# A change to a kernel

A Trainium2 kernel in raw Bass. Each change is traced through the code before it is run; then its result is given, and at the end why.

## The inputs

The reference program's inputs, by name, type and shape:

~~~text
L0_attn_hidden_states: float32 [4, 512, 256]
L0_attn_in_proj_w: float32 [1344, 256]
L0_attn_conv_w: float32 [768, 4]
L0_attn_conv_b: float32 [768]
L0_attn_dt_bias: float32 [64]
L0_attn_A_log: float32 [64]
L0_attn_D: float32 [64]
L0_attn_norm_w: float32 [512]
L0_attn_out_proj_w: float32 [256, 512]
L0_ffn_w_gate_up: float32 [2048, 256]
L0_ffn_w_proj: float32 [256, 1024]
~~~

## The kernel

This version passes the check below. Parts that the changes do not touch are left out, as marked.

~~~python
from contextlib import ExitStack
import numpy as np
import concourse.bass as bass
from concourse import mybir
F32 = mybir.dt.float32
F16 = mybir.dt.float16
BF16 = mybir.dt.bfloat16
ALU = mybir.AluOpType
ACT = mybir.ActivationFunctionType
P = 128
BATCH, SEQ, DM = 4, 512, 256
TPB = SEQ // P
TILES = BATCH * TPB
DIN, HEADS, STATE, TAPS = 512, 64, 128, 4
HD = DIN // HEADS
CONV = DIN + 2 * STATE
NCH = CONV // P
CB, CC = NCH - 2, NCH - 1
PROJ = DIN + CONV + HEADS
KT = DM // P
HID = 4 * DM
HALVES = HID // 512
HT = HID // P
GROUP = 64
EPS = 1e-5
EPS32 = float(np.finfo(np.float32).eps)
SIZES = [64, 32, 16, 8, 4, 2, 1]
LV = len(SIZES)
NSEG = LV + 1
SEG_END, SEG_START = LV - 1, LV
E_ALL, E_ONE = NSEG, NSEG + 1
ROUNDS = (NSEG + 2) // 2
XS2 = 2.0 ** 11
HS2 = 2.0 ** 10
_e = np.linspace(0.0, 1.0, 20001)[1:]
_z = _e / (2.0 + _e)
LOG1P = [float(c) for c in np.polynomial.polynomial.Polynomial.fit(_z * _z, np.log1p(_e) / _z, 5).convert().coef]
NQ = KT * 2 * HALVES + HT // 2
QR = 4
ITEMS = [[("level", l) for l in range(LV)] + [("off", 0)] * (i > 0) + [("state", 0)] * (i < TPB - 1)
         for i in range(TPB)]
FLAT = [(i, kind, l) for i in range(TPB) for kind, l in ITEMS[i]]
POOL_PRE = {1, 4}
N_ITEMS = len(FLAT)
def is_pre(kind, l):
    return kind == "state" or (kind == "level" and l < LV - 1)
def on_pool(kind, l):
    return kind == "level" and l in POOL_PRE
FIRST_OF = [sum(len(x) for x in ITEMS[:i]) for i in range(TPB + 1)]
PRE_AT = [sum(is_pre(k, l) for _, k, l in FLAT[:n]) for n in range(N_ITEMS + 1)]
PREP_AT = [sum(is_pre(k, l) and on_pool(k, l) for _, k, l in FLAT[:n]) for n in range(N_ITEMS + 1)]
PREV_AT = [PRE_AT[n] - PREP_AT[n] for n in range(N_ITEMS + 1)]
POST_AT = [sum(k != "state" for _, k, _ in FLAT[:n]) for n in range(N_ITEMS + 1)]
ST_AT = [sum(k == "state" for _, k, _ in FLAT[:n]) for n in range(N_ITEMS + 1)]
ITEM_OF_PRE = [n for n in range(N_ITEMS) if is_pre(FLAT[n][1], FLAT[n][2])]
N_PREP, N_PREV, N_POST, N_ST = PREP_AT[-1], PREV_AT[-1], POST_AT[-1], ST_AT[-1]
XR, TR = 4, 5
TURN_H, DOWN = 1, 2
GATE_UP = 3
GATE_Y, TURN_Y, MAMBA = 0, 4, 5
SIDE = 5
CB_NEXT = 6
DT_STEPS = 12
def user_before(n, ring, uses):
    if n >= ring:
        return 0, n - ring
    return 1, max(m for m in range(uses) if m % ring == n % ring)
def constants():
    k = np.arange(P)[:, None]
    r = np.arange(P)[None, :]
    seg, blk = [], []
# ... lines 72 to 79 left out
N_CONST = P * (1 + NSEG + 1 + LV)
def build(nc, x_in, wi_in, wo_in, wf_in, cw_in, cb_in, dtb_in, alog_in, d_in, nw_in, const_in, out):
    with ExitStack() as ctx:
        def sb(name, shape, dt=F32):
            return ctx.enter_context(nc.sbuf_tensor(name, shape, dt))
        def sem(name):
            return ctx.enter_context(nc.semaphore(name))
        bank = [ctx.enter_context(nc.psum_tensor(f"bank{i}", [P, 512], F32)) for i in range(8)]
        GB, UB = bank[0], bank[1]
        SCAN = [bank[2], bank[3]]
        TB = [bank[4], bank[5]]
        MB, OB = bank[6], bank[7]
# ... lines 92 to 104 left out
        def segm(k):
            return cst[:, P * (1 + k):P * (2 + k)]
# ... lines 107 to 176 left out
        def heads(ap):
            return ap.rearrange("p (h q) -> p h q", q=HD)
        def decay(t4, k):
            e = expo[:, t4, k, :] if isinstance(t4, int) else \
                expo[:, bass.ds(t4, 1), k, :].rearrange("p o h -> p (o h)")
            return spread(e)
        def at_expo(bb, k, n):
            e = expo[:, 0:TPB] if isinstance(bb, int) and bb % 2 == 0 else \
                expo[:, TPB:2 * TPB] if isinstance(bb, int) else expo[:, bass.ds((bb % 2) * TPB, TPB)]
            return e[:, :, k:k + n, :].rearrange("p i k h -> p k i h")
        def spread(ap):
            return ap.unsqueeze(2).to_broadcast([P, HEADS, HD])
        def at_tile(buf, t):
            return buf[:, t, :] if isinstance(t, int) else buf[:, bass.ds(t, 1), :].rearrange("p o n -> p (o n)")
        def at_tiles(buf, t, n):
            return buf[:, t:t + n, :] if isinstance(t, int) else buf[:, bass.ds(t, n), :]
        def tokens(buf, k, t, n):
            return buf[:, k, t:t + n] if isinstance(t, int) else buf[:, k, bass.ds(t, n)]
# ... lines 195 to 197 left out
            def bcast(v):
                return v.rearrange("(o n) -> o n", o=1).to_broadcast([P, HEADS])
# ... lines 200 to 220 left out
        def _(pe):
            mm = nc.tensor.matmul
            def front_a(bb):
                pe.wait_ge(s["ln_xn"], bb * TPB + TPB)
                for k in range(KT):
                    for i in range(TPB):
                        last = nc.tensor.transpose(TB[k][:, P * i:P * (i + 1)], xn[:, i, P * k:P * (k + 1)], ident)
                    last.then_inc(s["xnT_ps"], 1)
            def front_dt(bb):
                pe.wait_ge(s["xnT_sb"], bb * KT + KT)
                for i in range(TPB):
                    for k in range(KT):
                        last = mm(MB[:, HEADS * i:HEADS * (i + 1)], xnT[:, k, P * i:P * (i + 1)],
                                  wi[:, k, DIN + CONV:PROJ], start=k == 0, stop=k == KT - 1)
                last.then_inc(s["dt_ps"], 1)
            def front_gate(bb, i):
                if i >= 2:
                    pe.wait_ge(s["gate_silu"], bb * TPB + i - 1)
                for k in range(KT):
                    last = mm(bank[i % 2][:], xnT[:, k, P * i:P * (i + 1)], wi[:, k, 0:DIN],
                              start=k == 0, stop=k == KT - 1)
                last.then_inc(s["gate_ps"], 1)
            def channels(bb, c):
                if 2 <= c < CB:
                    pe.wait_ge(s["conv_d"], bb * NCH + c - 1)
                for k in range(KT):
                    last = mm(bank[c % 2][:], wi[:, k, DIN + P * c:DIN + P * (c + 1)], xnT[:, k, :],
                              start=k == 0, stop=k == KT - 1)
                last.then_inc(s["conv_ps"], 1)
            def back_x(bb, i):
                if i >= 2:
                    pe.wait_ge(s["xnat_sb"], bb * TPB + i - 1)
                for c in range(NCH - 2):
                    last = nc.tensor.transpose(TB[i % 2][:, P * c:P * (c + 1)], xcT[:, c, P * i:P * (i + 1)], ident)
                last.then_inc(s["xnat_ps"], 1)
            def back_b(bb):
                pe.wait_ge(s["xnat_sb"], bb * TPB + TPB - 1)
                for i in range(TPB):
                    last = nc.tensor.transpose(TB[0][:, P * i:P * (i + 1)], xcT[:, CB, P * i:P * (i + 1)], ident)
                last.then_inc(s["bnat_ps"], 1)
            def exponents(bb, rounds):
                da = da_all[:].rearrange("p i h -> p (i h)")
                for r in rounds:
                    if r >= 2:
                        pe.wait_ge(s["seg_exp"], bb * ROUNDS + r - 1)
                    for k in range(2 * r, min(2 * r + 2, NSEG + 1)):
                        n = TPB * HEADS * (k - 2 * r)
                        last = mm(TB[r % 2][:, n:n + TPB * HEADS], segm(k) if k < NSEG else ones, da,
                                  start=True, stop=True)
                    last.then_inc(s["seg_ps"], 1)
            def prepare(b, i):
                mm(OB[:, 0:P], xcT[:, CB, P * i:P * (i + 1)], xcT[:, CC, P * i:P * (i + 1)], start=True, stop=True)\
                    .then_inc(s["g_ps"], 1)
            def gate_up(b, i, q):
                if q == 1:
                    pe.wait_ge(s["ffn_h"], b * 2 * TPB + 2 * i + 1)
                for part, (dst, c0) in enumerate(((GB, 0), (UB, HALVES))):
                    n = 0
                    for half in (xhi, xlo):
                        for k in range(KT):
                            last = mm(dst[:], tokens(half, k, (b % 2) * SEQ + P * i, P), wq[:, 2 * HALVES * k + c0 + q, :],
                                      start=n == 0, stop=n == 2 * KT - 1)
                            n += 1
                last.then_inc(s["gu_ps"], 1)
            def scan_item(b, n, first):
                i, kind, l = FLAT[n]
                back, m = user_before(n, 2, N_ITEMS)
# ... lines 288 to 309 left out
                else:
                    lhs = bnat[:, i, :]
                mm(SCAN[n % 2][:], lhs, rhs, start=True, stop=True).then_inc(s["item_ps"], 1)
            def turn_h(t):
                pe.wait_ge(s["h_norm"], t + 1)
                for g in range(2):
                    for j in range(4):
                        c = 4 * g + j
                        last = nc.tensor.transpose(TB[g][:, P * j:P * (j + 1)], hn[:, P * c:P * (c + 1)], ident)
                    last.then_inc(s["hT_ps"], 1)
            def ffn_down(t):
                n = 0
                for g in range(2):
                    pe.wait_ge(s["hlo_sb"], 2 * t + g + 1)
                    for c in range(4 * g, 4 * g + 4):
                        for half in (hhiT, hloT):
                            last = mm(OB[:, 0:DM], half[:, P * c:P * (c + 1)],
                                      wq[:, KT * 2 * HALVES + c // 2, DM * (c % 2):DM * (c % 2 + 1)],
                                      start=n == 0, stop=n == 2 * HT - 1)
                            n += 1
                last.then_inc(s["ffn_ps"], 1)
            def turn_y(t):
                pe.wait_ge(s["hg_sb"], t + 1)
                for c in range(DIN // P):
                    last = nc.tensor.transpose(TB[0][:, P * c:P * (c + 1)], hg[:, P * c:P * (c + 1)], ident)
                last.then_inc(s["hgT_ps"], 1)
            def mamba_down(t):
                pe.wait_ge(s["hgT_sb"], t + 1)
                for c in range(DIN // P):
                    last = mm(MB[:, 0:DM], hgT[:, P * c:P * (c + 1)], wo[:, c, :], start=c == 0, stop=c == DIN // P - 1)
                last.then_inc(s["mamba_ps"], 1)
            def side(bb, i, j, first):
                if i == 0 and j == 0:
                    front_a(bb)
                if i == 0 and j == 1:
                    if not first:
                        pe.wait_ge(s["mamba_out"], (bb - 1) * TPB)
                    front_dt(bb)
                if i > 0 and j == 0:
                    pe.wait_ge(s["ffn_h"], ((bb - 1) * TPB + i) * 2 + 2)
                if i == 1 and j < 2:
                    front_gate(bb, 2 * j)
                    front_gate(bb, 2 * j + 1)
                if i == 1 and j == 2:
                    pe.wait_ge(s["dt_step"], (bb + 1) * DT_STEPS)
                    exponents(bb, range(2))
                if i == 1 and j == 3:
                    exponents(bb, range(2, ROUNDS))
                if i == 2:
                    channels(bb, j)
                if i == 3 and j < 2:
                    channels(bb, CB + j)
                if i == 3 and j == 2:
                    back_x(bb, 0)
                    back_x(bb, 1)
                if i == 3 and j == 3:
                    back_x(bb, 2)
                    back_x(bb, 3)
                    back_b(bb)
            def sequence(b, first, more):
                for i in range(TPB):
                    t = b * TPB + i
                    lo, hi = FIRST_OF[i], FIRST_OF[i + 1]
                    tail = i > 0 or not first
                    if i == 0:
                        pe.wait_ge(s["conv_d"], b * NCH + NCH)
                    elif i == 2 and more:
                        pe.wait_ge(s["gate_silu"], (b + 1) * TPB + TPB)
                    elif i == 3 and more:
                        pe.wait_ge(s["conv_d"], (b + 1) * NCH + NCH - 2)
                    else:
                        pe.wait_ge(s["ffn_h"], t * 2)
                    gate_up(b, i, 0)
                    for n in range(lo, hi):
                        scan_item(b, n, first)
                        if n == lo + TURN_H and tail:
                            if i == 0:
                                pe.wait_ge(s["bnat_sb"], b + 1)
                            elif i == 1 and more:
                                pe.wait_ge(s["xlo_sb"], (b + 2) * KT)
                            elif i == 2 and more:
                                pe.wait_ge(s["seg_exp"], (b + 2) * ROUNDS)
                            turn_h(t - 1)
                        if n == lo + DOWN and tail:
                            pe.wait_ge(s["g_masked"], t + 1)
                            ffn_down(t - 1)
                        if n == lo + GATE_UP:
                            gate_up(b, i, 1)
                        if n == lo + TURN_Y and tail:
                            turn_y(t - 1)
                        if n == lo + MAMBA and tail:
                            if i == 1 and more:
                                pe.wait_ge(s["dt_raw"], b + 2)
                            elif i > 1 or not first:
                                pe.wait_ge(s["mamba_out"], t - 1)
                            mamba_down(t - 1)
                        if more and n >= lo + SIDE and n - lo - SIDE < 3:
                            side(b + 1, i, n - lo - SIDE, first)
                        if n == lo + CB_NEXT and i < TPB - 1:
                            if tail:
                                pe.wait_ge(s["ffn_out"], t)
                            else:
                                pe.wait_ge(s["g_masked"], 1)
                            prepare(b, i + 1)
                    if more:
                        side(b + 1, i, 3, first)
                if more:
                    pe.wait_ge(s["ffn_out"], (b + 1) * TPB - 1)
                    pe.wait_ge(s["conv_out"], (b + 2) * NCH)
                    prepare(b + 1, 0)
            pe.wait_ge(s["const_in"], 16)
            pe.wait_ge(s["wi_in"], 16)
            front_a(0)
            front_dt(0)
            for i in range(TPB):
                front_gate(0, i)
            pe.wait_ge(s["gate_silu"], TPB)
            for c in range(NCH):
                if c == CB:
                    pe.wait_ge(s["conv_d"], NCH - 2)
                channels(0, c)
            pe.wait_ge(s["xlo_sb"], KT)
            pe.wait_ge(s["conv_out"], NCH - 2)
            for i in range(TPB):
                back_x(0, i)
            pe.wait_ge(s["conv_out"], NCH - 1)
            back_b(0)
            pe.wait_ge(s["groups_set"], 3)
# ... lines 438 to 445 left out
            pe.wait_ge(s["bnat_sb"], 1)
            pe.wait_ge(s["dt_step"], DT_STEPS)
            exponents(0, range(ROUNDS))
            pe.wait_ge(s["seg_exp"], ROUNDS)
            pe.wait_ge(s["conv_out"], NCH)
            prepare(0, 0)
            pe.wait_ge(s["q_done"], NQ)
# ... lines 453 to 460 left out
            turn_y(TILES - 1)
            pe.wait_ge(s["mamba_out"], TILES - 1)
            mamba_down(TILES - 1)
        @block.scalar
        def _(act):
            def run(out_ap, in_ap, func, name, **kw):
                nc.scalar.activation(out_ap, in_ap, func, **kw).then_inc(s[name], 1)
            def front_a(bb):
                for k in range(KT):
                    act.wait_ge(s["xnT_ps"], bb * KT + k + 1)
                    run(xnT[:, k, :], TB[k][:], ACT.Copy, "xnT_sb")
                    run(tokens(xhi, k, (bb % 2) * SEQ, SEQ), TB[k][:], ACT.Copy, "xhi_sb", scale=XS2)
            def front_dt(bb):
                act.wait_ge(s["dt_neg"], bb + 1)
                run(dexp[:], dneg[:], ACT.Exp, "dt_exp")
            def front_gate(bb, i):
                act.wait_ge(s["gate_ps"], bb * TPB + i + 1)
                run(at_tile(sgate, (bb % 2) * TPB + i), bank[i % 2][:], ACT.Silu, "gate_silu")
            def taps(bb, c):
                act.wait_ge(s["conv_ps"], bb * NCH + c + 1)
                if c >= 2:
                    act.wait_ge(s["conv_out"], bb * NCH + c - 1)
                run(ca[:, c % 2, :], bank[c % 2][:], ACT.Identity, "conv_a",
                    scale=convw[:, c, 3:4], bias=convb[:, c:c + 1])
                run(cb[:, c % 2, 1:SEQ], bank[c % 2][:, 0:SEQ - 1], ACT.Copy, "conv_b", scale=convw[:, c, 2:3])
            def conv_silu(bb, c):
                act.wait_ge(s["conv_e"], bb * NCH + c + 1)
                run(xcT[:, c, :], ca[:, c % 2, :], ACT.Silu, "conv_out")
            def back_x(bb, i):
                act.wait_ge(s["xnat_ps"], bb * TPB + i + 1)
                run(xnat[:, i, :], TB[i % 2][:], ACT.Copy, "xnat_sb")
            def back_b(bb):
                act.wait_ge(s["bnat_ps"], bb + 1)
                run(bnat[:].rearrange("p i n -> p (i n)"), TB[0][:], ACT.Copy, "bnat_sb")
            def exponents(bb, rounds):
                for r in rounds:
                    n = min(2, NSEG + 1 - 2 * r)
                    act.wait_ge(s["seg_ps"], bb * ROUNDS + r + 1)
                    run(at_expo(bb, 2 * r, n), TB[r % 2][:, 0:n * TPB * HEADS].rearrange(
                        "p (k i h) -> p k i h", i=TPB, h=HEADS), ACT.Exp, "seg_exp")
                if r == 1:
                    run(at_expo(bb, E_ONE, 1), da_all[:].unsqueeze(1), ACT.Exp, "one_exp")
            def half(b, i, q):
                t = b * TPB + i
                act.wait_ge(s["gu_ps"], t * 2 + q + 1)
                run(tf[:, q, :], GB[:], ACT.Silu, "ffn_silu", scale=1.0 / XS2)
            def norm_h(b, i):
                t = b * TPB + i
                act.wait_ge(s["ffn_h"], t * 2 + 2)
                run(hn, h, ACT.Square, "h_sumsq", accum_out=hss[:])
                act.wait_ge(s["h_sumsq"], t + 1)
                k = XS2 / HS2
                run(hv[:], hss[:], ACT.Copy, "h_var", scale=k * k / HID / XS2 ** 2, bias=EPS32 * k * k)
            def scale_h(b, i):
                t = b * TPB + i
                act.wait_ge(s["h_rstd"], t + 1)
                run(hn, h, ACT.Copy, "h_norm", scale=hr[:])
            def split_h(t):
                for g in range(2):
                    act.wait_ge(s["hT_ps"], t * 2 + g + 1)
                    run(hhiT[:, 512 * g:512 * (g + 1)], TB[g][:], ACT.Copy, "hhi_sb")
            def norm_y(t):
                act.wait_ge(s["hg_sb"], t + 1)
                run(hgT[:], hg[:], ACT.Square, "hg_sumsq", accum_out=hgss[:])
                act.wait_ge(s["hg_sumsq"], t + 1)
                run(hgv[:], hgss[:], ACT.Copy, "hg_var", scale=1.0 / DIN, bias=EPS)
            def ffn_out(t, i, behind):
                act.wait_ge(s["ffn_ps"], t + 1)
                if behind:
                    act.wait_ge(s["out_ready"], t - 1)
                run(fout[:, i % 2, :], OB[:, 0:DM], ACT.Silu, "ffn_out", scale=1.0 / HS2)
            def turn_y(t):
                act.wait_ge(s["hgT_ps"], t + 1)
                run(hgT[:], TB[0][:], ACT.Copy, "hgT_sb")
            def side(bb, i, j):
                if i == 0 and j == 0:
                    front_a(bb)
                if i == 0 and j == 2:
                    front_dt(bb)
                if i == 1 and j < 2:
                    front_gate(bb, 2 * j)
                    front_gate(bb, 2 * j + 1)
                if i == 1 and j == 2:
                    exponents(bb, range(2))
                if i == 1 and j == 3:
                    exponents(bb, range(2, ROUNDS))
                if i == 2:
                    taps(bb, j)
                    if j > 0:
                        conv_silu(bb, j - 1)
                    if j == 3:
                        conv_silu(bb, j)
                if i == 3 and j < 2:
                    taps(bb, CB + j)
                if i == 3 and j == 2:
                    conv_silu(bb, CB)
                    act.wait_ge(s["item_ps"], bb * N_ITEMS)
                    conv_silu(bb, CC)
                    act.wait_ge(s["y_init"], bb * TPB)
                    back_x(bb, 0)
                    back_x(bb, 1)
                if i == 3 and j == 3:
                    back_x(bb, 2)
                    back_x(bb, 3)
                    back_b(bb)
            def sequence(b, first, more):
                for i in range(TPB):
                    t = b * TPB + i
                    tail = i > 0 or not first
                    half(b, i, 0)
                    if tail:
                        split_h(t - 1)
                    half(b, i, 1)
                    if tail:
                        ffn_out(t - 1, i - 1, i > 2 or not first)
                        norm_y(t - 1)
                        turn_y(t - 1)
                    for j in range(4):
                        if more:
                            side(b + 1, i, j)
                        if j == 1:
                            norm_h(b, i)
                        if j == 2:
                            scale_h(b, i)
            act.wait_ge(s["small_in"], 16 * 6)
            run(aneg[:], aneg[:], ACT.Exp, "aexp")
            front_a(0)
# ... lines 588 to 598 left out
            with act.Fori(0, NQ // QR) as r:
                act.wait_ge(s["wf_in"], r * 16 + 16)
                for j in range(QR):
                    run(at_tile(wq, r * QR + j), wstage[:, j, :], ACT.Copy, "q_cast")
                    run(wabs[:, j, :], wstage[:, j, :], ACT.Abs, "q_abs")
                act.wait_ge(s["q_sum"], r * QR + QR)
            exponents(0, range(2))
            exponents(0, range(2, ROUNDS))
# ... lines 607 to 615 left out
        def _(pool):
            tt = nc.gpsimd.tensor_tensor
            def rsqrt(v, r, n_var, n_rstd, count):
                pool.wait_ge(s[n_var], count)
                tt(r, v, mhalf[:, 0:v.shape[1]], ALU.pow).then_inc(s[n_rstd], 1)
            def front_a(bb):
                rsqrt(vareps[:], rstd[:], "ln_vareps", "ln_rstd", bb + 1)
            def conv_add(bb, c):
                pool.wait_ge(s["conv_d"], bb * NCH + c + 1)
                tt(ca[:, c % 2, 1:SEQ], ca[:, c % 2, 1:SEQ], cb[:, c % 2, 1:SEQ], ALU.add).then_inc(s["conv_e"], 1)
            def pre(b, n, first):
                i, kind, l = FLAT[n]
                m = PRE_AT[n]
                if l == min(POOL_PRE):
                    pool.wait_ge(s["xdt_sb"], b * TPB + i + 1)
                    pool.wait_ge(s["seg_exp"], (b + 1) * ROUNDS)
                back, before = user_before(m, XR, N_PREV + N_PREP)
                if back == 0 or not first:
                    pool.wait_ge(s["item_ps"], (b - back) * N_ITEMS + ITEM_OF_PRE[before] + 1)
                tt(heads(src[:, m % XR, :]), heads(xdt[:, i % 2, :]), decay((b % 2) * TPB + i, l),
                   ALU.mult).then_inc(s["pre_p"], 1)
            def start_y(b, i):
                t = b * TPB + i
                pool.wait_ge(s["coef_sb"], t + 1)
                pool.wait_ge(s["xnat_sb"], t + 1)
                tt(heads(yacc[:, i % 2, :]), heads(xnat[:, i, :]), spread(coef[:, i % 2, :]),
                   ALU.mult).then_inc(s["y_init"], 1)
            def gate_y(t, i, gates):
                tt(hg[:], yacc[:, i % 2, :], at_tile(sgate, gates), ALU.mult).then_inc(s["hg_sb"], 1)
            def norm_y(t, i):
                rsqrt(hgv[:], hgr[:, i % 2:i % 2 + 1], "hg_var", "hg_rstd", t + 1)
            def join(t, i):
                pool.wait_ge(s["mamba_out"], t + 1)
                tt(at_tile(xall, t), at_tile(xall, t), fout[:, i % 2, :], ALU.add).then_inc(s["out_ready"], 1)
            def side(bb, i, j):
                if i == 2:
                    conv_add(bb, j)
                if i == 3 and j < 2:
                    conv_add(bb, CB + j)
            def sequence(b, first, more):
                for i in range(TPB):
                    t = b * TPB + i
                    lo, hi = FIRST_OF[i], FIRST_OF[i + 1]
                    tail = i > 0 or not first
                    pres = [n for n in range(lo, hi) if is_pre(*FLAT[n][1:]) and on_pool(*FLAT[n][1:])]
                    pre(b, pres.pop(0), first)
                    start_y(b, i)
                    for n in range(lo, hi):
                        kind = FLAT[n][1]
                        if pres and pres[0] <= n + 2:
                            pre(b, pres.pop(0), first)
                        if kind == "state":
                            if i > 0:
                                pool.wait_ge(s["item_ps"], b * N_ITEMS + n)
                                tt(heads(state[:]), heads(state[:]), decay((b % 2) * TPB + i, E_ALL),
                                   ALU.mult).then_inc(s["state_decay"], 1)
                        else:
                            r = POST_AT[n]
                            pool.wait_ge(s["post"], b * N_POST + r + 1)
                            if n == lo:
                                pool.wait_ge(s["y_init"], t + 1)
                            else:
                                pool.wait_ge(s["y_add"], b * N_POST + r)
                            tt(yacc[:, i % 2, :], yacc[:, i % 2, :], res[:, r % TR, :], ALU.add)\
                                .then_inc(s["y_add"], 1)
                        if n == lo + GATE_Y and tail:
                            gate_y(t - 1, i - 1, (b % 2) * TPB + i - 1 if i > 0 else ((b + 1) % 2) * TPB + TPB - 1)
                        if n == lo + TURN_Y and tail:
                            norm_y(t - 1, i - 1)
                        if n == lo + MAMBA + 2 and tail:
                            join(t - 1, i - 1)
                        if n == lo + 1 and i == 0 and more:
                            front_a(b + 1)
                        if more and n >= lo + SIDE and n - lo - SIDE < 3:
                            side(b + 1, i, n - lo - SIDE)
                        if n == lo + SIDE + 1:
                            rsqrt(hv[:], hr[:], "h_var", "h_rstd", t + 1)
                    if more:
                        side(b + 1, i, 3)
                    pool.wait_ge(s["y_add"], b * N_POST + POST_AT[hi])
            nc.gpsimd.memset(mhalf[:], -0.5).then_inc(s["mhalf_set"], 1)
            pool.wait_ge(s["mhalf_set"], 1)
            front_a(0)
            for c in range(NCH):
                conv_add(0, c)
            with pool.Fori(0, NQ // QR) as r:
                for j in range(QR):
                    c = r * QR + j
# ... lines 704 to 716 left out
        def _(dve):
            v = nc.vector
            stt = v.scalar_tensor_tensor
            def front_stats(bb):
                for i in range(TPB):
                    v.bn_stats(stats[:, i, :], at_tile(xall, bb * TPB + i)).then_inc(s["ln_stats"], 1)
            def front_var(bb):
                dve.wait_ge(s["ln_stats"], bb * TPB + TPB)
                step = [0]
                def chain(ins):
                    step[0] += 1
                    ins.then_inc(s["ln_step"], 1)
                    dve.wait_ge(s["ln_step"], bb * 6 + step[0])
                mean, gap, spread_ = meanvar[:, :, 0], meanvar[:, :, 1], meanvar[:, :, 2]
                chain(v.tensor_tensor(mean, stats[:, :, 1], stats[:, :, 4], ALU.add))
                chain(v.tensor_scalar(mean, mean, 0.5, None, ALU.mult))
                chain(v.tensor_tensor(gap, stats[:, :, 1], stats[:, :, 4], ALU.subtract))
                chain(v.tensor_tensor(gap, gap, gap, ALU.mult))
                chain(v.tensor_tensor(spread_, stats[:, :, 2], stats[:, :, 5], ALU.add))
                chain(stt(spread_, gap, DM / 4.0, spread_, ALU.mult, ALU.add))
                v.tensor_scalar(vareps[:], spread_, 1.0 / DM, EPS, ALU.mult, ALU.add).then_inc(s["ln_vareps"], 1)
            def front_xn(bb):
                dve.wait_ge(s["ln_rstd"], bb + 1)
                for i in range(TPB):
                    v.tensor_scalar(xn[:, i, :], at_tile(xall, bb * TPB + i), meanvar[:, i, 0:1], rstd[:, i:i + 1],
                                    ALU.subtract, ALU.mult).then_inc(s["ln_xn"], 1)
            def front_xlo(bb):
                for k in range(KT):
                    dve.wait_ge(s["xhi_sb"], bb * KT + k + 1)
                    stt(tokens(xlo, k, (bb % 2) * SEQ, SEQ), TB[k][:], XS2, tokens(xhi, k, (bb % 2) * SEQ, SEQ),
                        ALU.mult, ALU.subtract).then_inc(s["xlo_sb"], 1)
            def front_dt(bb):
                dve.wait_ge(s["dt_ps"], bb + 1)
                v.tensor_tensor(dtraw[:], MB[:, 0:TPB * HEADS].rearrange("p (i h) -> p i h", h=HEADS),
                                dtb[:].unsqueeze(1).to_broadcast([P, TPB, HEADS]), ALU.add).then_inc(s["dt_raw"], 1)
                dve.wait_ge(s["dt_raw"], bb + 1)
                stt(dneg[:], dtraw[:], -1.0, dtraw[:], ALU.mult, ALU.min).then_inc(s["dt_neg"], 1)
            def dt_steps(bb, k0, k1):
                dt = at_tiles(dt_all, (bb % 2) * TPB, TPB)
                steps = [
                    lambda: v.tensor_scalar(dden[:], dexp[:], 2.0, None, ALU.add),
                    lambda: v.reciprocal(dden[:], dden[:]),
                    lambda: v.tensor_tensor(dz[:], dexp[:], dden[:], ALU.mult),
                    lambda: v.tensor_tensor(dw[:], dz[:], dz[:], ALU.mult),
                    lambda: v.tensor_scalar(dacc[:], dw[:], LOG1P[5], None, ALU.mult),
                    lambda: stt(dacc[:], dacc[:], LOG1P[4], dw[:], ALU.add, ALU.mult),
                    lambda: stt(dacc[:], dacc[:], LOG1P[3], dw[:], ALU.add, ALU.mult),
                    lambda: stt(dacc[:], dacc[:], LOG1P[2], dw[:], ALU.add, ALU.mult),
                    lambda: stt(dacc[:], dacc[:], LOG1P[1], dw[:], ALU.add, ALU.mult),
                    lambda: stt(dacc[:], dacc[:], LOG1P[0], dz[:], ALU.add, ALU.mult),
                    lambda: stt(dt, dtraw[:], 0.0, dacc[:], ALU.max, ALU.add),
                    lambda: v.tensor_tensor(da_all[:], dt, aneg[:].unsqueeze(1).to_broadcast([P, TPB, HEADS]),
                                            ALU.mult),
                ]
                for k in range(k0, k1):
                    if k == 0:
                        dve.wait_ge(s["dt_exp"], bb + 1)
                    else:
                        dve.wait_ge(s["dt_step"], bb * DT_STEPS + k)
                    steps[k]().then_inc(s["dt_step"], 1)
            def conv_taps(bb, c):
                dve.wait_ge(s["conv_b"], bb * NCH + c + 1)
                for j, (tap, name) in enumerate(((1, "conv_c"), (0, "conv_d"))):
                    sh = TAPS - 1 - tap
                    stt(ca[:, c % 2, sh:SEQ], bank[c % 2][:, 0:SEQ - sh], convw[:, c, tap:tap + 1],
                        ca[:, c % 2, sh:SEQ], ALU.mult, ALU.add).then_inc(s[name], 1)
                    if j == 0:
                        dve.wait_ge(s["conv_c"], bb * NCH + c + 1)
            def prepare(b, i):
                t = b * TPB + i
                dve.wait_ge(s["xnat_sb"], t + 1)
                v.tensor_tensor(heads(xdt[:, i % 2, :]), heads(xnat[:, i, :]), spread(at_tile(dt_all, (b % 2) * TPB + i)),
                                ALU.mult).then_inc(s["xdt_sb"], 1)
                dve.wait_ge(s["g_ps"], t + 1)
                stt(gjunk[:], OB[:, 0:P], 1.0, ident, ALU.mult, ALU.mult,
                    accum_out=gdiag[:, i % 2:i % 2 + 1]).then_inc(s["g_diag"], 1)
                v.tensor_tensor(gmask[:, i % 2, :, :], OB[:, 0:P].unsqueeze(1).to_broadcast([P, LV, P]), blkm,
                                ALU.mult).then_inc(s["g_masked"], 1)
                dve.wait_ge(s["g_diag"], t + 1)
                stt(coef[:, i % 2, :], at_tile(dt_all, (b % 2) * TPB + i), gdiag[:, i % 2:i % 2 + 1], dskip[:],
                    ALU.mult, ALU.add).then_inc(s["coef_sb"], 1)
            def pre(b, n, first):
                i, kind, l = FLAT[n]
                m = PRE_AT[n]
                e = SEG_END if kind == "state" else l
                back, before = user_before(m, XR, N_PREV + N_PREP)
                if back == 0 or not first:
                    dve.wait_ge(s["item_ps"], (b - back) * N_ITEMS + ITEM_OF_PRE[before] + 1)
                v.tensor_tensor(heads(src[:, m % XR, :]), heads(xdt[:, i % 2, :]), decay((b % 2) * TPB + i, e),
                                ALU.mult).then_inc(s["pre_v"], 1)
            def half(b, i, q):
                t = b * TPB + i
                dve.wait_ge(s["ffn_silu"], t * 2 + q + 1)
                v.tensor_tensor(h[:, 512 * q:512 * (q + 1)], tf[:, q, :], UB[:], ALU.mult).then_inc(s["ffn_h"], 1)
            def split_h(t):
                for g in range(2):
                    dve.wait_ge(s["hhi_sb"], t * 2 + g + 1)
                    v.tensor_tensor(hloT[:, 512 * g:512 * (g + 1)], TB[g][:], hhiT[:, 512 * g:512 * (g + 1)],
                                    ALU.subtract).then_inc(s["hlo_sb"], 1)
            def mamba_out(t, i):
                dve.wait_ge(s["hg_rstd"], t + 1)
                dve.wait_ge(s["ffn_out"], t + 1)
                dve.wait_ge(s["mamba_ps"], t + 1)
                stt(fout[:, i % 2, :], MB[:, 0:DM], hgr[:, i % 2:i % 2 + 1], fout[:, i % 2, :],
                    ALU.mult, ALU.mult).then_inc(s["mamba_out"], 1)
            def side(bb, i, j):
                if i == 0 and j == 0:
                    front_xlo(bb)
                if i == 0 and j == 2:
                    front_dt(bb)
                if i == 2:
                    conv_taps(bb, j)
                if i == 3 and j < 2:
                    conv_taps(bb, CB + j)
            def sequence(b, first, more):
                for i in range(TPB):
                    t = b * TPB + i
                    lo, hi = FIRST_OF[i], FIRST_OF[i + 1]
                    tail = i > 0 or not first
                    pres = [n for n in range(lo, hi) if is_pre(*FLAT[n][1:]) and not on_pool(*FLAT[n][1:])]
                    dve.wait_ge(s["xdt_sb"], t + 1)
                    if i == 0:
                        dve.wait_ge(s["seg_exp"], (b + 1) * ROUNDS)
                        dve.wait_ge(s["one_exp"], b + 1)
                    while pres and pres[0] <= lo + 2:
                        pre(b, pres.pop(0), first)
                    if more and i == 0:
                        front_stats(b + 1)
                    if tail:
                        dve.wait_ge(s["h_norm"], t)
                    half(b, i, 0)
                    for n in range(lo, hi):
                        kind, l = FLAT[n][1:]
                        if pres and pres[0] <= n + 2:
                            pre(b, pres.pop(0), first)
                        dve.wait_ge(s["item_ps"], b * N_ITEMS + n + 1)
                        if kind == "state" and i == 0:
                            v.tensor_copy(state[:], SCAN[n % 2][:]).then_inc(s["state_new"], 1)
                        elif kind == "state":
                            dve.wait_ge(s["state_decay"], b * (N_ST - 1) + i)
                            v.tensor_tensor(state[:], SCAN[n % 2][:], state[:], ALU.add).then_inc(s["state_new"], 1)
                        else:
                            e = SEG_START if kind == "off" else (E_ONE if l == LV - 1 else l)
                            r = POST_AT[n]
                            back, before = user_before(r, TR, N_POST)
                            if back == 0 or not first:
                                dve.wait_ge(s["y_add"], (b - back) * N_POST + before + 1)
                            v.tensor_tensor(heads(res[:, r % TR, :]), heads(SCAN[n % 2][:]),
                                            decay((b % 2) * TPB + i, e), ALU.mult).then_inc(s["post"], 1)
                        if n == lo + TURN_H and tail:
                            split_h(t - 1)
                        if n == lo and i == 0 and more:
                            front_var(b + 1)
                        if n == lo + GATE_UP:
                            half(b, i, 1)
                        if n == lo + GATE_UP and i == 0 and more:
                            front_xn(b + 1)
                        if more and n >= lo + SIDE and n - lo - SIDE < 3:
                            side(b + 1, i, n - lo - SIDE)
                        if n == lo + MAMBA + 1 and tail:
                            mamba_out(t - 1, i - 1)
                        if more and i == 1 and n < lo + 5:
                            dt_steps(b + 1, 2 + 2 * (n - lo), 4 + 2 * (n - lo))
                        if n == lo + CB_NEXT and i < TPB - 1:
                            prepare(b, i + 1)
                    if more:
                        side(b + 1, i, 3)
                    if more and i == 0:
                        dt_steps(b + 1, 0, 2)
                if more:
                    prepare(b + 1, 0)
            dve.wait_ge(s["x0_in"], 16)
            front_stats(0)
            front_var(0)
            front_xn(0)
            front_xlo(0)
# ... lines 893 to 906 left out
            def quant_rest(c, j):
                dve.wait_ge(s["q_hat"], c + 1)
                v.tensor_tensor(wpos[:, j, :], wpos[:, j, :], at_tile(wq, c), ALU.subtract).then_inc(s["q_diff"], 1)
                dve.wait_ge(s["q_diff"], c + 1)
                v.tensor_tensor(at_tile(wq, c), at_tile(wq, c), wpos[:, j, :], ALU.add).then_inc(s["q_done"], 1)
            def quant_signs(c, j):
                dve.wait_ge(s["q_sum"], c + 1)
                v.tensor_scalar(wscale[:, j, :], SCAN[j % 2][:], 1.0 / GROUP, 1e-8, ALU.mult, ALU.max)\
                    .then_inc(s["q_scale"], 1)
                dve.wait_ge(s["q_scale"], c + 1)
                stt(wpos[:, j, :], wscale[:, j, :], above, at_tile(wq, c), ALU.mult, ALU.is_lt)\
                    .then_inc(s["q_pos"], 1)
                stt(wneg[:, j, :], wscale[:, j, :], -above, at_tile(wq, c), ALU.mult, ALU.is_gt)\
                    .then_inc(s["q_neg"], 1)
# ... lines 921 to 939 left out
def kernel(**inputs):
# ... lines 941 to 961 left out
    for name, v in arrays.items():
        v = np.ascontiguousarray(v)
        maps[f"in_{name}"] = v
        aps.append(nc.dram_tensor(f"in_{name}", v.shape, mybir.dt.from_np(v.dtype), kind="ExternalInput").ap())
    o = nc.dram_tensor("out_0", (BATCH * SEQ, DM), F32, kind="ExternalOutput").ap()
# ... lines 967 to 970 left out
~~~

## The check

Each version is built for the chip and then run in the instruction-level simulator with its race detector on. The run must end, and the outputs must be finite and agree with the reference within bounds. A version can fail by a data race, a semaphore race, a deadlock, NaN or inf, wrong values, a read of memory that it has not written, or a refusal by the build. The simulator fills memory that was never written with NaN and refuses most reads of bytes that still belong to an earlier tile.

## Change 1, to the kernel above

~~~diff
--- before.py
+++ after.py
@@ -30,6 +30,7 @@
 SEG_END, SEG_START = LV - 1, LV
 E_ALL, E_ONE = NSEG, NSEG + 1
 ROUNDS = (NSEG + 2) // 2
+DECAYS = range(2), range(2, ROUNDS)
 XS2 = 2.0 ** 11
 HS2 = 2.0 ** 10
 _e = np.linspace(0.0, 1.0, 20001)[1:]
@@ -55,11 +56,17 @@
 ITEM_OF_PRE = [n for n in range(N_ITEMS) if is_pre(FLAT[n][1], FLAT[n][2])]
 N_PREP, N_PREV, N_POST, N_ST = PREP_AT[-1], PREV_AT[-1], POST_AT[-1], ST_AT[-1]
 XR, TR = 4, 5
-TURN_H, DOWN = 1, 2
-GATE_UP = 3
-GATE_Y, TURN_Y, MAMBA = 0, 4, 5
-SIDE = 5
-CB_NEXT = 6
+TURN_H, DOWN = 1, 3
+GATE_UP = 2
+TURN_Y, MAMBA = 4, 5
+CB_NEXT = 5
+SIDE, SHARES = 4, 5
+FRONT = {(0, 1): [("turn_x", 0)], (0, 2): [("dt", 0), ("gate", 0)], (0, 3): [("gate", 1)],
+         (0, 4): [("gate", 2), ("gate", 3)],
+         (1, 0): [("conv", 0)], (1, 1): [("conv", 1)], (1, 3): [("decays", 0)], (1, 4): [("decays", 1)],
+         (2, 0): [("conv", 2)], (2, 1): [("conv", 3)], (2, 3): [("conv", 4)],
+         (3, 0): [("conv", 5)], (3, 1): [("back_x", 0)], (3, 2): [("back_x", 1)], (3, 3): [("back_x", 2)],
+         (3, 4): [("back_x", 3), ("back_b", 0)]}
 DT_STEPS = 12
 def user_before(n, ring, uses):
     if n >= ring:
@@ -339,33 +346,29 @@
                     last = mm(MB[:, 0:DM], hgT[:, P * c:P * (c + 1)], wo[:, c, :], start=c == 0, stop=c == DIN // P - 1)
                 last.then_inc(s["mamba_ps"], 1)
             def side(bb, i, j, first):
-                if i == 0 and j == 0:
-                    front_a(bb)
-                if i == 0 and j == 1:
-                    if not first:
-                        pe.wait_ge(s["mamba_out"], (bb - 1) * TPB)
-                    front_dt(bb)
                 if i > 0 and j == 0:
                     pe.wait_ge(s["ffn_h"], ((bb - 1) * TPB + i) * 2 + 2)
-                if i == 1 and j < 2:
-                    front_gate(bb, 2 * j)
-                    front_gate(bb, 2 * j + 1)
-                if i == 1 and j == 2:
-                    pe.wait_ge(s["dt_step"], (bb + 1) * DT_STEPS)
-                    exponents(bb, range(2))
-                if i == 1 and j == 3:
-                    exponents(bb, range(2, ROUNDS))
-                if i == 2:
-                    channels(bb, j)
-                if i == 3 and j < 2:
-                    channels(bb, CB + j)
-                if i == 3 and j == 2:
-                    back_x(bb, 0)
-                    back_x(bb, 1)
-                if i == 3 and j == 3:
-                    back_x(bb, 2)
-                    back_x(bb, 3)
-                    back_b(bb)
+                for part, k in FRONT.get((i, j), []):
+                    if part == "turn_x":
+                        front_a(bb)
+                    elif part == "dt":
+                        if not first:
+                            pe.wait_ge(s["mamba_out"], (bb - 1) * TPB)
+                        front_dt(bb)
+                    elif part == "gate":
+                        if k == 0:
+                            pe.wait_ge(s["ffn_h"], (bb - 1) * TPB * 2 + 2)
+                        front_gate(bb, k)
+                    elif part == "conv":
+                        channels(bb, k)
+                    elif part == "decays":
+                        if k == 0:
+                            pe.wait_ge(s["dt_step"], (bb + 1) * DT_STEPS)
+                        exponents(bb, DECAYS[k])
+                    elif part == "back_x":
+                        back_x(bb, k)
+                    elif part == "back_b":
+                        back_b(bb)
             def sequence(b, first, more):
                 for i in range(TPB):
                     t = b * TPB + i
@@ -373,10 +376,10 @@
                     tail = i > 0 or not first
                     if i == 0:
                         pe.wait_ge(s["conv_d"], b * NCH + NCH)
-                    elif i == 2 and more:
+                    elif i == 1 and more:
                         pe.wait_ge(s["gate_silu"], (b + 1) * TPB + TPB)
-                    elif i == 3 and more:
-                        pe.wait_ge(s["conv_d"], (b + 1) * NCH + NCH - 2)
+                    elif more:
+                        pe.wait_ge(s["conv_d"], (b + 1) * NCH + (2 if i == 2 else CC))
                     else:
                         pe.wait_ge(s["ffn_h"], t * 2)
                     gate_up(b, i, 0)
@@ -403,7 +406,7 @@
                             elif i > 1 or not first:
                                 pe.wait_ge(s["mamba_out"], t - 1)
                             mamba_down(t - 1)
-                        if more and n >= lo + SIDE and n - lo - SIDE < 3:
+                        if more and 0 <= n - lo - SIDE < SHARES - 1:
                             side(b + 1, i, n - lo - SIDE, first)
                         if n == lo + CB_NEXT and i < TPB - 1:
                             if tail:
@@ -412,7 +415,7 @@
                                 pe.wait_ge(s["g_masked"], 1)
                             prepare(b, i + 1)
                     if more:
-                        side(b + 1, i, 3, first)
+                        side(b + 1, i, SHARES - 1, first)
                 if more:
                     pe.wait_ge(s["ffn_out"], (b + 1) * TPB - 1)
                     pe.wait_ge(s["conv_out"], (b + 2) * NCH)
@@ -533,36 +536,28 @@
                 act.wait_ge(s["hgT_ps"], t + 1)
                 run(hgT[:], TB[0][:], ACT.Copy, "hgT_sb")
             def side(bb, i, j):
-                if i == 0 and j == 0:
-                    front_a(bb)
-                if i == 0 and j == 2:
-                    front_dt(bb)
-                if i == 1 and j < 2:
-                    front_gate(bb, 2 * j)
-                    front_gate(bb, 2 * j + 1)
-                if i == 1 and j == 2:
-                    exponents(bb, range(2))
-                if i == 1 and j == 3:
-                    exponents(bb, range(2, ROUNDS))
-                if i == 2:
-                    taps(bb, j)
-                    if j > 0:
-                        conv_silu(bb, j - 1)
-                    if j == 3:
-                        conv_silu(bb, j)
-                if i == 3 and j < 2:
-                    taps(bb, CB + j)
-                if i == 3 and j == 2:
-                    conv_silu(bb, CB)
-                    act.wait_ge(s["item_ps"], bb * N_ITEMS)
-                    conv_silu(bb, CC)
-                    act.wait_ge(s["y_init"], bb * TPB)
-                    back_x(bb, 0)
-                    back_x(bb, 1)
-                if i == 3 and j == 3:
-                    back_x(bb, 2)
-                    back_x(bb, 3)
-                    back_b(bb)
+                for part, k in FRONT.get((i, j), []):
+                    if part == "turn_x":
+                        front_a(bb)
+                    elif part == "gate":
+                        front_gate(bb, k)
+                    elif part == "conv":
+                        taps(bb, k)
+                    elif part == "decays":
+                        exponents(bb, DECAYS[k])
+                    elif part == "back_x":
+                        if k == 0:
+                            act.wait_ge(s["y_init"], bb * TPB)
+                        back_x(bb, k)
+                    elif part == "back_b":
+                        back_b(bb)
+                    if part == "gate" and k == 1:
+                        front_dt(bb)
+                for part, k in FRONT.get((i, j - 1), []):
+                    if part == "conv":
+                        if k == CC:
+                            act.wait_ge(s["item_ps"], bb * N_ITEMS)
+                        conv_silu(bb, k)
             def sequence(b, first, more):
                 for i in range(TPB):
                     t = b * TPB + i
@@ -575,7 +570,7 @@
                         ffn_out(t - 1, i - 1, i > 2 or not first)
                         norm_y(t - 1)
                         turn_y(t - 1)
-                    for j in range(4):
+                    for j in range(SHARES):
                         if more:
                             side(b + 1, i, j)
                         if j == 1:
@@ -648,10 +643,9 @@
                 pool.wait_ge(s["mamba_out"], t + 1)
                 tt(at_tile(xall, t), at_tile(xall, t), fout[:, i % 2, :], ALU.add).then_inc(s["out_ready"], 1)
             def side(bb, i, j):
-                if i == 2:
-                    conv_add(bb, j)
-                if i == 3 and j < 2:
-                    conv_add(bb, CB + j)
+                for part, k in FRONT.get((i, j), []):
+                    if part == "conv":
+                        conv_add(bb, k)
             def sequence(b, first, more):
                 for i in range(TPB):
                     t = b * TPB + i
@@ -678,7 +672,7 @@
                                 pool.wait_ge(s["y_add"], b * N_POST + r)
                             tt(yacc[:, i % 2, :], yacc[:, i % 2, :], res[:, r % TR, :], ALU.add)\
                                 .then_inc(s["y_add"], 1)
-                        if n == lo + GATE_Y and tail:
+                        if n == lo and tail:
                             gate_y(t - 1, i - 1, (b % 2) * TPB + i - 1 if i > 0 else ((b + 1) % 2) * TPB + TPB - 1)
                         if n == lo + TURN_Y and tail:
                             norm_y(t - 1, i - 1)
@@ -686,12 +680,12 @@
                             join(t - 1, i - 1)
                         if n == lo + 1 and i == 0 and more:
                             front_a(b + 1)
-                        if more and n >= lo + SIDE and n - lo - SIDE < 3:
+                        if more and 0 <= n - lo - SIDE < SHARES - 1:
                             side(b + 1, i, n - lo - SIDE)
                         if n == lo + SIDE + 1:
                             rsqrt(hv[:], hr[:], "h_var", "h_rstd", t + 1)
                     if more:
-                        side(b + 1, i, 3)
+                        side(b + 1, i, SHARES - 1)
                     pool.wait_ge(s["y_add"], b * N_POST + POST_AT[hi])
             nc.gpsimd.memset(mhalf[:], -0.5).then_inc(s["mhalf_set"], 1)
             pool.wait_ge(s["mhalf_set"], 1)
@@ -820,14 +814,13 @@
                 stt(fout[:, i % 2, :], MB[:, 0:DM], hgr[:, i % 2:i % 2 + 1], fout[:, i % 2, :],
                     ALU.mult, ALU.mult).then_inc(s["mamba_out"], 1)
             def side(bb, i, j):
-                if i == 0 and j == 0:
-                    front_xlo(bb)
-                if i == 0 and j == 2:
-                    front_dt(bb)
-                if i == 2:
-                    conv_taps(bb, j)
-                if i == 3 and j < 2:
-                    conv_taps(bb, CB + j)
+                for part, k in FRONT.get((i, j), []):
+                    if part == "turn_x":
+                        front_xlo(bb)
+                    elif part == "dt":
+                        front_dt(bb)
+                    elif part == "conv":
+                        conv_taps(bb, k)
             def sequence(b, first, more):
                 for i in range(TPB):
                     t = b * TPB + i
@@ -842,9 +835,6 @@
                         pre(b, pres.pop(0), first)
                     if more and i == 0:
                         front_stats(b + 1)
-                    if tail:
-                        dve.wait_ge(s["h_norm"], t)
-                    half(b, i, 0)
                     for n in range(lo, hi):
                         kind, l = FLAT[n][1:]
                         if pres and pres[0] <= n + 2:
@@ -863,24 +853,28 @@
                                 dve.wait_ge(s["y_add"], (b - back) * N_POST + before + 1)
                             v.tensor_tensor(heads(res[:, r % TR, :]), heads(SCAN[n % 2][:]),
                                             decay((b % 2) * TPB + i, e), ALU.mult).then_inc(s["post"], 1)
-                        if n == lo + TURN_H and tail:
+                        if n == lo:
+                            if tail:
+                                dve.wait_ge(s["h_norm"], t)
+                            half(b, i, 0)
+                        if n == lo + TURN_H + 1 and tail:
                             split_h(t - 1)
                         if n == lo and i == 0 and more:
                             front_var(b + 1)
-                        if n == lo + GATE_UP:
+                        if n == lo + GATE_UP + 1:
                             half(b, i, 1)
                         if n == lo + GATE_UP and i == 0 and more:
                             front_xn(b + 1)
-                        if more and n >= lo + SIDE and n - lo - SIDE < 3:
+                        if more and 0 <= n - lo - SIDE < SHARES - 1:
                             side(b + 1, i, n - lo - SIDE)
                         if n == lo + MAMBA + 1 and tail:
                             mamba_out(t - 1, i - 1)
                         if more and i == 1 and n < lo + 5:
                             dt_steps(b + 1, 2 + 2 * (n - lo), 4 + 2 * (n - lo))
-                        if n == lo + CB_NEXT and i < TPB - 1:
+                        if n == lo + CB_NEXT + 1 and i < TPB - 1:
                             prepare(b, i + 1)
                     if more:
-                        side(b + 1, i, 3)
+                        side(b + 1, i, SHARES - 1)
                     if more and i == 0:
                         dt_steps(b + 1, 0, 2)
                 if more:
~~~

### Trace

1. Hunks in order.
 - Constants: DOWN 2→3, GATE_UP 3→2, CB_NEXT 6→5, SIDE 5→4, SHARES=5. New tables DECAYS and FRONT. GATE_Y dropped.
 - PE `side`: driven by FRONT. Touches TB, MB, banks 0/1 and their semaphores.
 - PE `sequence`: bank waits for i=1, 2, 3 altered; five shares.
 - ACT `side`: FRONT-driven; `front_dt` follows gate 1; `conv_silu` runs one share after its taps.
 - Pool: `conv_add` from FRONT, `gate_y` at `n == lo`, five shares.
 - DVE: `side` from FRONT; `half` 0 moved after item lo, `split_h` to lo+2, `half` 1 to lo+3, `prepare` to lo+6.

2. Numbers. Items per tile are 8, 9, 9, 8, so FIRST_OF = 0, 8, 17, 26, 34. Shares j=0..3 fall at lo+4..lo+7, and j=4 after the loop. Every tile reaches lo+7, so no share is lost. FRONT holds turn_x, dt, gates 0..3, conv 0..5, decays 0..1, back_x 0..3 and back_b once each. `range(2)` and `range(2, ROUNDS)`, with ROUNDS=5, cover all rounds. Printed uses of GATE_Y are gone.

3. Does the later `half` 0 starve PE? PE needs `ffn_h >= 2t+1` in `gate_up` q=1 at lo+2, after scan items lo..lo+2 are issued. DVE gives it after item lo, needing only ACT's silu of `gate_up` 0 and `h_norm >= t` from the previous tile. DVE then takes items lo+1 and lo+2, runs `split_h` at lo+2 (PE turned h at lo+1), and `half` 1 at lo+3. PE issues scan lo+3 before `ffn_down`, so that item is available. No cycle.

4. Batch 0, tile 0 (first, so tail False). PE `front_a(1)` at n=5 waits `ln_xn >= 8`. DVE gives it through `front_var` at n=0, Pool's rsqrt at n=1 and `front_xn` at n=2. At n=6 PE has `dt`; `first` is True so the `mamba_out` wait is skipped. DVE `front_dt` at n=6 waits `dt_ps >= 2`, which PE supplies. Gate 0 waits `ffn_h >= 2`, so banks 0 and 1 are free after both halves. ACT reaches gate 1 at j=3 and then `dt_neg >= 2`, already produced. `dt_steps(1,0,2)` waits `dt_exp`, which follows. Batch 0's tile 0 runs.

5. sgate: does gate 3's slot, written in tile 0, collide with `gate_y(t-1)` reading slot 3 of the same half when b>0? ACT runs `norm_y(t-1)` first with `act.wait_ge(s["hg_sb"], t + 1)`, where that argument is the earlier tile. The reader has finished.

6. Tile 1: conv 0 at lo+4 waits `ffn_h >= 4` for b=0, given at DVE lo+3. `dt_steps` reach 12 at lo+4; PE decays come at lo+7, after `dgT`-side TB[0] use was closed by the `hgT_sb` wait in `mamba_down` at lo+5. TB[1] was read by `split_h`, closed by `hlo_sb`.
 Correction of a name: that semaphore chain is `hgT_ps`/`hgT_sb`; there is no `dgT`.

7. Tile 2: conv 4 at lo+7 writes bank 0. `if 2 <= c < CB` gives c=4 no wait of its own, and channels(3) waited only for conv 1 to finish (conv_d 2 of the batch). Is conv 2 still read there? DVE runs `conv_taps(2)` at lo+4, before `post` of lo+5. Reuse of SCAN by item lo+7 should need that post, and the Trainium skill (PSUM page) gives VectorE a strict FIFO queue. The deciding wait in `scan_item` is partly left out, so this place stays a lesser risk. `conv_taps` itself waits `conv_b`, so ACT's read is covered along with it.

8. Tile 3: conv 5 uses bank 1; `gate_up` waited for `conv_d` +5. ACT's `conv_silu(CC)` at j=1 waits all 34 items of the batch. PE's only near dependency, back_x(2) at lo+7 on `xnat_sb`, is met by ACT's back_x(0), placed before that wait, and scan item lo+7 is issued before the share. `back_b` reads xcT CB, silued at (2,4), ahead of tile 3's ACT halves. No cycle.

9. OB: PE `prepare(b, i+1)` at lo+5 waits `ffn_out >= t`; `ffn_down(t-1)` was at lo+3 and ACT's `ffn_out` follows half 1 at DVE lo+3. DVE `prepare` at lo+6 then reads OB. Next `ffn_down` waits `g_masked`. Closed.

10. Batch 1, tile 0: t=4, lo=0, first False, more True, tail True. Is step 4's `dt` part still satisfiable with the wait enabled? PE at n=5 runs `mamba_down(3)`, its wait `mamba_out >= 3` being met. At n=6, share j=2, it executes
 `pe.wait_ge(s["mamba_out"], (bb - 1) * TPB)` with bb=2: `mamba_out >= 4`. Only then comes `front_dt(2)`, which raises `dt_ps` to 3.

11. Who raises `mamba_out` from 3 to 4? Only DVE's `mamba_out(3, ...)`, guarded by `if n == lo + MAMBA + 1 and tail`, hence at n=6. In the same iteration, above it, stands `side(b + 1, i, n - lo - SIDE)`, with n-lo-SIDE = 2. FRONT[(0, 2)] begins with `("dt", 0)`, so DVE enters `front_dt(2)` and executes `dve.wait_ge(s["dt_ps"], bb + 1)`, that is `dt_ps >= 3`.

12. Can another increment free either side? `dt_ps` is incremented only in PE `front_dt`, once per batch: batches 0 and 1 give 2. `mamba_out` counts tiles 0..2, giving 3. DVE cannot pass to its `mamba_out` call, since the wait sits ahead in its own stream; PE cannot pass to `front_dt`. Before the change DVE's `front_dt` was at j=2 with SIDE=5, n=7, after the n=6 `mamba_out`, so the cycle is new. The way batches are dispatched is left out, but `(bb - 1) * TPB` and the tail logic give the same relation for any non-first batch with a successor.

13. Weighing: PE waits for DVE's `mamba_out` number 4, while DVE waits for PE's `dt_ps` number 3. This holds on every schedule in batch 1. The bank 0 reuse of step 7 comes earlier in time but appears ordered through the SCAN post, hence only possible. The forecast is a deadlock in tile 0 of batch 1.

Verdict before the run: it deadlocks (chance of passing: 3 in 100).

### Result

The version deadlocked.

~~~text
DeadlockException: Deadlock detected!
simulate(): machine quiescent with 7 timeline(s) still parked — deadlock:
  Core 0: PE waits for DVE, DVE waits for PE.
  The program has branches, so an instruction said to be still to come may never run.
  Core 0: PE is stuck at I-4842 (FusedRegOps, just before kernel.py:240): mamba_out (Sem184) is 3 and must be >= 4. DVE I-4013 (TensorScalarPtr, kernel.py:814) would add 1, but comes 3 instructions after I-4007, where DVE is stuck; 8 more instructions would add to it.
  Core 0: DVE is stuck at I-4007 (TensorTensor, kernel.py:744): dt_ps (Sem131) is 2 and must be >= 3. PE I-787 (Matmult, kernel.py:240) would add 1, but comes 8 instructions after I-4842, where PE is stuck.
  Core 0: ACT is stuck at I-4868 (FusedRegOps, just before kernel.py:470): gate_ps (Sem136) is 8 and must be >= 9. PE I-794 (Matmult, kernel.py:247) would add 1, but comes 11 instructions after I-4842, where PE is stuck; 3 more instructions would add to it.
  Core 0: PL is stuck at I-4892 (FusedRegOps, just before kernel.py:644): mamba_out (Sem184) is 3 and must be >= 4. DVE I-4013 (TensorScalarPtr, kernel.py:814) would add 1, but comes 3 instructions after I-4007, where DVE is stuck; 8 more instructions would add to it.
  Core 0: SP is stuck at I-4829 (FusedRegOps, just before kernel.py:225): out_ready (Sem185) is 3 and must be >= 4. PL I-2770 (TensorTensor, kernel.py:644) would add 1, but comes 1 instruction after I-4892, where PL is stuck; 8 more instructions would add to it.
~~~

## Trying a fix

Steps 10 to 13 found it: PE's `mamba_out` is 3 and needs 4, while DVE's `dt_ps` is 2 and needs 3. SIDE=4 set it off. DVE must issue `mamba_out(t - 1, i - 1)` before the `side` share of its iteration.

~~~diff
--- before.py
+++ after.py
@@ -866,8 +866,8 @@
                         if n == lo + GATE_UP and i == 0 and more:
                             front_xn(b + 1)
+                        if n == lo + MAMBA + 1 and tail:
+                            mamba_out(t - 1, i - 1)
                         if more and 0 <= n - lo - SIDE < SHARES - 1:
                             side(b + 1, i, n - lo - SIDE)
-                        if n == lo + MAMBA + 1 and tail:
-                            mamba_out(t - 1, i - 1)
                         if more and i == 1 and n < lo + 5:
                             dt_steps(b + 1, 2 + 2 * (n - lo), 4 + 2 * (n - lo))
~~~

At lo+6 DVE raises `mamba_out` to 4 before it waits for `dt_ps`; PE's `mamba_down` at lo+5, Pool's `norm_y` at lo+4 and ACT's `ffn_out` precede it, so no new cycle forms. Other tiles have no DVE work in share 2, so only tile 0 changes order. The remaining risk is a hidden race: bank 0 reuse by conv 4 likely rests on a SCAN wait that is left out. Counts stay equal. Chance of passing: 87 in 100.

The patched version passed the check.

The run confirms the order at lo+6 in the simulator; the patched version was not run on a chip. The patch cures the fault: `mamba_out` is raised before DVE waits for `dt_ps`, with no wait added. It gives up only that DVE's `front_dt` could precede `mamba_out`, and keeps the change's shares. The forecast's word on bank 0 was a guess at a left-out wait, which this run did not test alone.

## Why change 1 failed

The rule comes from the code: each queue runs in its own order, so a wait must not stand ahead of the increment that the other engine needs before it can answer. In the earlier kernel DVE's `front_dt` fell at n = 7, after the `mamba_out` call at n = 6, and that protected it.

A chip would hang too (not run): the debugging page of the Trainium skill names an unsatisfiable set of semaphore waits as a cause of hangs.

The trace in hindsight. The forecast before the first run was right, and steps 10 to 12 decided it. Two side remarks are false. Step 1 lists DVE's `half` 1 at lo+3 and `prepare` at lo+6 among the moves; both stood at those slots before, since the lower constants are offset by the added 1. Step 9 says "ACT's `ffn_out` follows half 1 at DVE lo+3"; in the code it follows ACT's own `half(b, i, 1)` and waits for `ffn_ps`, not for DVE's half. The closing of OB still holds through `ffn_out >= t`. Step 7 rested on the left-out wait in `scan_item`; the patched version keeps the same conv 4 placement and no race was reported there, so that doubt is settled for the simulator. The batch dispatch that step 12 left open agrees with the message.

To carry over. When shares of work are moved to other item slots, compare the order inside each queue for all engines that wait on each other, directly or through a third: a wait must not stand ahead of the increment that the other engine needs before it can answer. Trace the first non-first batch, where guarded waits such as `if not first` become active.
